# A change to a kernel

A Trainium2 kernel in raw Bass. Each change is traced through the code before it is run; then its result is given, and at the end why.

## The inputs

From the reference program:

~~~python
kernel_name = 'mk_xattn_ffn_d4_seqx_r4_7f59fb'
~~~

The reference program's inputs, by name, type and shape:

~~~text
x: float32 [4, 512, 512]
ctx_1024: float32 [4, 512, 256]
fside_BxSx2_0: float32 [4, 512, 2]
L0_xattn_in_proj_w: float32 [512, 256]
L0_xattn_conv_w: float32 [512, 4]
L0_xattn_conv_b: float32 [512]
L0_xattn_x_proj_w: float32 [48, 512]
L0_xattn_dt_proj_w: float32 [512, 16]
L0_xattn_dt_proj_b: float32 [512]
L0_xattn_A_log: float32 [512, 16]
L0_xattn_D: float32 [512]
L0_ffn_gate_W_packed: int32 [4096, 256]
L0_ffn_gate_scales: float32 [4096, 16]
L0_ffn_up_W_packed: int32 [4096, 256]
L0_ffn_up_scales: float32 [4096, 16]
L0_ffn_down_W_packed: int32 [512, 2048]
L0_ffn_down_scales: float32 [512, 128]
L1_xattn_Wq: float32 [512, 512]
L1_xattn_Wkv: float32 [256, 1024]
L1_xattn_Wout: float32 [512, 512]
L1_xattn_bout: float32 [512]
L1_ffn_w_gate: float32 [2048, 512]
L1_ffn_w_up: float32 [2048, 512]
L1_ffn_w_down: float32 [512, 2048]
L2_xattn_Wq: float32 [128, 256]
L2_xattn_bq: float32 [128]
L2_xattn_Wk: float32 [128, 256]
L2_xattn_bk: float32 [128]
L2_ffn_w1: float32 [2048, 512]
L2_ffn_g1: float32 [512]
L2_ffn_w2: float32 [2048, 512]
L2_ffn_g2: float32 [512]
L2_ffn_w3: float32 [512, 2048]
L2_ffn_g3: float32 [2048]
L3_xattn_in_proj_w: float32 [512, 256]
L3_xattn_conv_w: float32 [512, 1, 4]
L3_xattn_conv_b: float32 [512]
L3_xattn_x_proj_w: float32 [48, 512]
L3_xattn_dt_proj_w: float32 [512, 16]
L3_xattn_dt_proj_b: float32 [512]
L3_xattn_A_log: float32 [512, 16]
L3_xattn_D: float32 [512]
L3_ffn_W_gate: float32 [16, 512]
L3_ffn_W_qkv: float32 [1536, 512]
~~~

## The kernel

This version passes the check below. Parts that the changes do not touch are left out, as marked.

~~~python
from contextlib import ExitStack
import numpy as np
import concourse.bass as bass
from concourse import mybir
F32 = mybir.dt.float32
BF16 = mybir.dt.bfloat16
F16 = mybir.dt.float16
F32R = mybir.dt.float32r
I32 = mybir.dt.int32
ALU = mybir.AluOpType
ACT = mybir.ActivationFunctionType
AX = mybir.AxisListType
P = 128
B, L, D = 4, 512, 512
# ... lines 15 to 17 left out
KD = D // P
# ... lines 19 to 23 left out
        self.eng, self.sem, self.n, self.base = eng, sem, 0, 0
# ... lines 25 to 35 left out
        self.nc, self.ctx, self.count = nc, ctx, 0
# ... lines 37 to 39 left out
        self.ident = self.sb("ident", [P, P])
# ... lines 41 to 48 left out
    def sem(self, name):
        return self.nc.alloc_semaphore(name)
# ... lines 51 to 56 left out
        self.EB, self.R, self.N, self.TAPS = in_w.shape[0] // P, dt_w.shape[1], a_log.shape[1], conv_w.shape[1]
# ... lines 58 to 82 left out
def stage_start(chip, x, ctx_dram, weights):
    nc = chip.nc
    X, ctxT, ident = chip.X, chip.ctxT, chip.ident
    with ExitStack() as st:
        cn = chip.sb("ctx_rows", [P, NT, C], F32, st)
        pt = chip.ps("ctx_pt", [P, 2, 4, P], F32, st)
        s_c = chip.sem("start_ctx")
# ... lines 90 to 93 left out
        def _(sp):
            sp.dma_start(cn[:], ctx_dram.rearrange("b (t p) c -> p (b t) c", p=P)).then_inc(s_c, 16)
# ... lines 96 to 99 left out
        def _(pool):
            pool.memset(ident[:], 0.0).then_inc(s_one, 1)
# ... lines 102 to 105 left out
        def _(pe):
            pe.wait_ge(s_id, 1)
            pe.wait_ge(s_c, 16)
# ... lines 109 to 125 left out
        def _(dve):
            dve.wait_ge(s_id, 1)
            dve.tensor_copy(chip.identb[:], ident[:]).then_inc(s_idb, 1)
# ... lines 129 to 181 left out
def stage_mamba(chip, name, bc_dram, weights, then=None, given=None):
    nc, X, XN, ctxT, ident = chip.nc, chip.X, chip.XN, chip.ctxT, chip.ident
    EB, R, N, TAPS, W = weights.EB, weights.R, weights.N, weights.TAPS, weights.W
    EH = EB // 2
    FIRST, NB = 1 if given else 0, B + 1 if then else B
    NU = 2 * N
    with ExitStack() as st:
        def sb(n, shape, dt=F32):
            return chip.sb(f"{name}_{n}", shape, dt, st)
        def sem(n):
            return chip.sem(f"{name}_{n}")
        in_T, x_T, dt_T = sb("in_T", [P, KC, EB * P]), sb("x_T", [P, EB, W]), sb("dt_T", [R, EB * P])
        a_in, a_neg = weights.a_in, sb("a_neg", [P, EB, N])
        parked, bc_parked = then[1:] if then else given if given else (None, None)
# ... lines 196 to 200 left out
        xdbl, positive = sb("xdbl", [W, L]), XN[:, 3 * TB:4 * TB, :]
        u, delta, du = ([sb(f"{n}{i}", [P, EB, L]) for i in range(2)] for n in ("u", "delta", "du"))
        NH, NA, ND = 4, 3, 4
        dB = [sb(f"dB{i}", [P, EH, L])[:] for i in range(2)]
# ... lines 205 to 211 left out
        ps_y, ps_w = chip.ps(name + "_y", [P, EH, L], F32, st), chip.ps(name + "_w", [P, 2, L], F32, st)
# ... lines 213 to 216 left out
        def owned(n):
            return sum(own(i) for i in range(n))
# ... lines 219 to 221 left out
        s_wg, s_wgc, s_diag, s_park = sem("reweigh"), sem("reweigh_copied"), sem("diagonals"), sem("parked")
        s_given, s_gu = [sem(f"given{h}") for h in range(2)], sem("given_u")
        s_a, s_skip, s_pad = sem("a"), sem("skip"), sem("padded")
        s_x, s_xin, s_conv, s_u = sem("x_proj_in"), sem("xin"), sem("conv"), sem("u")
# ... lines 226 to 232 stand in the diff
        s_ad, s_ap = sem("added_first"), sem("added_second")
        s_z, s_y0, s_yt, s_add = sem("gate"), sem("y_start"), sem("y_transposed"), sem("added")
        s_yz = [sem("gated_first"), sem("gated_second")]
# ... lines 236 to 242 stand in the diff
        REWEIGH_LAG = 1 if given else 3
        DIAGONALS = {(0, 3 + e): e for e in range(EB)} if given else {(2, 20 + e): e for e in range(EB)} if then else {}
        def project_at(b):
            return (3, 4, 5, 6) if b < FIRST else PROJECT
# ... lines 247 to 253 stand in the diff
            for k in range(NU):
                here = []
                if b and k in TURN:
                    here.append(("turn", b - 1, TURN.index(k)))
                here += [("reweigh", b, i) for i in REWEIGH.get((b, k), ())]
                if b + 1 < NB:
                    if k in project_at(b):
                        here.append(("project", b + 1, project_at(b).index(k)))
                    if k in CONV:
                        here.append(("conv", b + 1, CONV.index(k)))
                    if k == XDBL:
# ... lines 265 to 270 stand in the diff
        PLACE = {item: n for n, item in enumerate(ITEMS)}
        def bank(*item):
            return ps_w[:, PLACE[item] % 2, :]
        @block.sync
        def _(sp):
            def park_or_load(i, h):
                part = parked[i][:, h * EH:(h + 1) * EH, :]
                here = (u, delta, du)[i][0][:, h * EH:(h + 1) * EH, :]
                if given:
                    sp.dma_start(here, part).then_inc(s_given[h] if i else s_gu, 16)
                else:
                    sp.dma_start(part, here).then_inc(s_park, 16)
# ... lines 283 to 290 left out
            if given:
# ... lines 292 to 301 left out
                    park_or_load(i, 1)
            for b in range(NB):
                if b >= FIRST:
                    sp.wait_ge(s_dblc, b + 1)
# ... lines 306 to 312 stand in the diff
                    sp.wait_ge(s_park, 96)
                    break
                if then and b == 1:
                    sp.wait_ge(s_wt, 1)
# ... lines 317 to 320 left out
        def first_weights(pe):
            pe.wait_ge(weights.s_rows, weights.ROWS)
            for k in range(KC):
                for e in range(EB):
                    m = pe.transpose(ps_w[:, k, e * P:(e + 1) * P], in_rows[:, e, k * P:(k + 1) * P], ident[:])
            for e in range(EB):
                m = pe.transpose(ps_y[:, 0, e * W:(e + 1) * W], x_rows[:, e * P:(e + 1) * P], ident[0:W, 0:W])
                m = pe.transpose(ps_y[0:R, 1, e * P:(e + 1) * P], dt_rows[:, e, :], ident[:])
            m.then_inc(s_wt, 1)
            pe.wait_ge(s_wc, 3)
            pe.wait_ge(s_skip, EB)
            pe.wait_ge(s_diag, EB * TAPS)
            pe.wait_ge(s_pad, 2)
# ... lines 334 to 340 stand in the diff
            def free_bank(n):
                if n < 2:
                    return
                kind, b, i = ITEMS[n - 2]
                if kind == "reweigh":
                    pe.wait_ge(s_wgc, i + 1)
                elif kind == "project":
                    pe.wait_ge(s_xin, b * EB + i + 1)
                elif kind == "conv":
                    pe.wait_ge(s_u, b * EB + i + 1)
                elif kind == "xdbl":
# ... lines 352 to 357 stand in the diff
                out = bank(kind, b, i)
                free_bank(PLACE[kind, b, i])
                if kind == "reweigh":
                    pe.wait_ge(nxt.s_rows, nxt.ROWS)
                    for e in range(EB):
                        cols = slice(e * P, (e + 1) * P)
                        if i < KC:
                            m = pe.transpose(out[:, cols], in_rows[:, e, i * P:(i + 1) * P], ident[:])
                        elif i == KC:
                            m = pe.transpose(out[:, e * W:(e + 1) * W], x_rows[:, cols], ident[0:W, 0:W])
                        else:
                            m = pe.transpose(out[0:R, cols], dt_rows[:, e, :], ident[:])
                    m.then_inc(s_wg, 1)
                elif kind == "project":
                    if i == 0 and b >= (FIRST if given else B):
# ... lines 373 to 376 left out
                    m.then_inc(s_x, 1)
                elif kind == "conv":
                    pe.wait_ge(s_xin, b * EB + i + 1)
                    if given:
                        pe.wait_ge(s_pad, 2)
                        pe.wait_ge(s_diag, EB * TAPS)
                    elif b == B:
# ... lines 384 to 386 left out
                    m.then_inc(s_conv, 1)
                elif kind == "xdbl":
                    pe.wait_ge(s_u, (b + 1) * EB)
                    for e in range(EB):
                        m = pe.matmul(out[0:W], x_T[:, e, :], u[b % 2][:, e, :], start=(e == 0), stop=(e == EB - 1))
                    m.then_inc(s_dbl, 1)
# ... lines 393 to 398 stand in the diff
                    for e in range(EB):
                        m = pe.transpose(out[:, e * P:(e + 1) * P], gate(b)[:, e, i * P:(i + 1) * P], ident[:])
                    m.then_inc(s_yt, 1)
            def y_start(b, h, j):
                if 2 * b + h:
                    pe.wait_ge(s_yz[j], 2 * b + h)
                elif given:
# ... lines 406 to 408 left out
                pe.matmul(ps_y[:, j, :], skip[:, h * EH + j, :], u[b % 2][:, h * EH + j, :],
                          start=True, stop=True).then_inc(s_y0, 1)
            def add_dve(n):
                pe.wait_ge(s_hd, n + 1)
                pe.matmul(ps_y[:, 0, :], ident[:], HD[n % NH], start=False, stop=True,
                          skip_group_check=True).then_inc(s_ad, 1)
            def add_pool(n):
# ... lines 416 to 419 left out
                pe.matmul(ps_y[:, 1, :], ident[:], HP[n % NH], start=False, stop=True,
                          skip_group_check=True).then_inc(s_ap, 1)
            for item in ITEMS[:BEFORE]:
# ... lines 423 to 440 left out
            for item in ITEMS[-TB:]:
                work(*item)
        @block.scalar
        def _(act):
# ... lines 445 to 451 stand in the diff
                act.copy(in_T[:], ps_w[:, 0:KC, :]).then_inc(s_wc, 1)
                act.copy(x_T[:], ps_y[:, 0, 0:EB * W].rearrange("p (e w) -> p e w", e=EB)).then_inc(s_wc, 1)
                act.copy(dt_T[:], ps_y[0:R, 1, :]).then_inc(s_wc, 1)
            act.wait_ge(s_pad, 2)
            def reweigh(b, i):
                act.wait_ge(s_wg, i + 1)
                out = bank("reweigh", b, i)
                if i < KC:
                    act.copy(in_T[:, i, :], out).then_inc(s_wgc, 1)
                elif i == KC:
                    act.copy(x_T[:], out[:, 0:EB * W].rearrange("p (e w) -> p e w", e=EB)).then_inc(s_wgc, 1)
                else:
                    act.copy(dt_T[:], out[0:R]).then_inc(s_wgc, 1)
            def copy_in(b, e):
                act.wait_ge(s_x, b * EB + e + 1)
                if b:
                    act.wait_ge(s_err, b)
                    act.wait_ge(s_conv, b * EB)
                act.copy(xin[:, e, TAPS - 1:], bank("project", b, e)).then_inc(s_xin, 1)
            def silu(b, e):
                act.wait_ge(s_conv, b * EB + e + 1)
# ... lines 473 to 479 stand in the diff
            def gates(b):
                act.wait_ge(norm.s_sh, 1)
                if b >= 2:
                    act.wait_ge(s_yt, TB * (b - 1))
# ... lines 484 to 487 left out
            def copy_xdbl(b):
                act.wait_ge(s_dbl, b + 1)
                if b > FIRST:
                    act.wait_ge(s_bcd, 16 * (b - FIRST))
                    act.wait_ge(s_dt, b * EB)
                act.copy(xdbl[:], bank("xdbl", b, 0)[0:W]).then_inc(s_dblc, 1)
# ... lines 494 to 500 stand in the diff
                               bias=small(b)[:, e, TAPS + 1:TAPS + 2]).then_inc(s_relu, 1)
            def exp_part(b):
                act.wait_ge(s_ab, (b + 1) * EB)
                act.wait_ge(s_conv, (b + 1) * EB)
                act.activation(xin[:, :, TAPS - 1:], delta[b % 2][:], ACT.Exp, scale=-1.0).then_inc(s_e, 1)
# ... lines 506 to 511 stand in the diff
                for e in range(EB):
                    silu(0, e)
                copy_xdbl(0)
                for e in range(EB):
                    step(0, e)
# ... lines 517 to 524 stand in the diff
                    if b < FIRST and k % N == 0:
                        act.wait_ge(s_given[k // N], 32)
                    if k == SILU[0]:
                        gates(b)
                    for i in REWEIGH.get((b, k - REWEIGH_LAG), ()):
                        reweigh(b, i)
                    if b + 1 < NB:
                        if k - LAG in project_at(b):
                            copy_in(b + 1, project_at(b).index(k - LAG))
                        if k in SILU:
                            for e in range(2):
                                silu(b + 1, 2 * SILU.index(k) + e)
                        if k - LAG == XDBL:
                            copy_xdbl(b + 1)
                        if k - LAG in STEP:
                            step(b + 1, STEP.index(k - LAG))
                        if k == EXP:
# ... lines 542 to 547 stand in the diff
                            act.wait_ge(s_sc, i - NA + 1)
                        act.activation(dA[:, i % NA, :], delta[b % 2][:, e, :], ACT.Exp,
# ... lines 550 to 575 stand in the diff
                    if n >= ND:
                        pool.wait_ge(s_sc, 2 * (n - ND + 1))
                    pool.tensor_tensor(dB[n % ND][:], du[b % 2][:, h * EH:(h + 1) * EH, :],
                                       BC[n % NS][:, 0:1, :].broadcast_to([P, EH, L]), ALU.mult).then_inc(s_dB, 1)
# ... lines 580 to 584 left out
        def _(dve):
            ch = Chain(dve, s_c)
# ... lines 587 to 589 left out
            def diagonals(e, values):
                for k in range(TAPS):
                    dve.tensor_scalar(taps[:, e, k, :], ident[:], values[:, e, k:k + 1], None, ALU.mult).then_inc(s_diag, 1)
            dve.wait_ge(weights.s_small, weights.SMALL)
            for e in range(EB):
                dve.tensor_scalar(skip[:, e, :], ident[:], weights.small[:, e, TAPS + 2:TAPS + 3], None,
                                  ALU.mult).then_inc(s_skip, 1)
# ... lines 597 to 604 stand in the diff
                ex, t = xin[:, :, TAPS - 1:], du[b % 2]
# ... lines 606 to 618 stand in the diff
                dve.wait_ge(s_z, EB * (b + 1))
                at = gate(b)[:, h * EH + j, :]
                dve.tensor_tensor(at, at, ps_y[:, j, :], ALU.mult).then_inc(s_yz[j], 1)
            def add_y(b, t):
                dve.wait_ge(s_yt, b * TB + t + 1)
                at = X[:, b * TB + t, :]
                dve.tensor_tensor(at, at, bank("turn", b, t), ALU.add).then_inc(s_add, 1)
            def first_scan(n):
# ... lines 627 to 631 left out
                dve.tensor_tensor_scan(ps_H[:], dA[:, 2 * n % NA, :], dB[n % ND][:, 0, :], 0.0,
                                       ALU.mult, ALU.add).then_inc(s_sc, 1)
            def second_scan(n, out):
# ... lines 635 to 637 left out
                elif n >= NH:
                    dve.wait_ge(s_ap, n - NH + 1)
                dve.tensor_tensor_scan(out, dA[:, (2 * n + 1) % NA, :], dB[n % ND][:, 1, :], 0.0,
                                       ALU.mult, ALU.add).then_inc(s_sc, 1)
# ... lines 642 to 648 left out
                dve.wait_ge(s_sc, 2 * n + 2)
                if n >= NH:
                    dve.wait_ge(s_ap, n - NH + 1)
                dve.tensor_tensor(HP[n % NH], ps_H[:], BC[n % NS][:, 1, :], ALU.mult).then_inc(s_ho, 1)
# ... lines 653 to 659 stand in the diff
                        norm.inverse(dve)
                    if (b, k) in DIAGONALS:
                        if then:
                            dve.wait_ge(nxt.s_small, nxt.SMALL)
                            dve.wait_ge(s_conv, B * EB)
                        diagonals(DIAGONALS[b, k], nxt.small)
                    if k % N in GATED and b * 2 + k // N:
                        gated(b * 2 + k // N - 1, GATED.index(k % N))
                    if b and k - 2 in TURN:
                        add_y(b - 1, TURN.index(k - 2))
# ... lines 670 to 677 stand in the diff
                        first_product(n)
                        second_scan(n, ps_H[:])
                        second_product(n)
                    else:
                        second_scan(n, HP[n % NH])
                        first_product(n)
            for j in range(EH):
# ... lines 685 to 687 left out
def transpose_norm(chip, name, xnT, preload=lambda sp: None):
    XN, ident = chip.XN, chip.ident
    with ExitStack() as st:
# ... lines 691 to 698 left out
        def _(pe):
            for t in range(NT):
                if t >= 8:
                    pe.wait_ge((s_a, s_d)[t % 2], (t - 8) // 2 + 1)
                for k in range(width):
                    m = pe.transpose(pt[:, t % 8, k * P:(k + 1) * P], XN[:, t, k * P:(k + 1) * P], ident[:])
                m.then_inc(s_t, 1)
        @block.scalar
        def _(act):
            for t in range(0, NT, 2):
                act.wait_ge(s_t, t + 1)
                act.copy(xnT[:, :, t * P:(t + 1) * P],
# ... lines 711 to 719 left out
def split_norm_transposed(chip, name, high, low, preload):
    XN, ident = chip.XN, chip.ident
    with ExitStack() as st:
# ... lines 723 to 728 left out
        def bank(t):
            return pt[:, t % 8, :].rearrange("p (k t) -> p k t", k=KD)
# ... lines 731 to 734 left out
        def _(pe):
            for t in range(NT):
# ... lines 737 to 739 left out
                for k in range(KD):
                    m = pe.transpose(pt[:, t % 8, k * P:(k + 1) * P], XN[:, t, k * P:(k + 1) * P], ident[:])
                m.then_inc(s_t, 1)
        @block.scalar
        def _(act):
            norm.root(act)
            norm.odd_rows(act)
            for t in range(NT):
                act.wait_ge(s_t, t + 1)
                act.activation(at(high, t), bank(t), ACT.Copy, scale=X_UP).then_inc(s_h, 1)
# ... lines 750 to 758 left out
def stage_ffn4(chip, name, parked, ternary, gate_w, gate_s, up_w, up_s, down_w, down_s):
    nc, X, XN, ctxT, ident = chip.nc, chip.X, chip.XN, chip.ctxT, chip.ident
    F = gate_w.shape[0]
    G = F // 512
# ... lines 763 to 767 left out
    with ExitStack() as st:
        def sb(n, shape, dt=F32):
            return chip.sb(f"{name}_{n}", shape, dt, st)
        def sem(n):
            return chip.sem(f"{name}_{n}")
# ... lines 773 to 777 left out
        def load(sp, g, first=False):
# ... lines 779 to 810 left out
        s_g, s_u, s_gel, s_int, s_dn = sem("gate"), sem("up"), sem("gelu"), sem("inter"), sem("down")
# ... lines 812 to 822 left out
        TURN_INTO = {(g, q): (g * 14 - 14 + 2 * (q - 9), 2) for g in range(1, G - 1) for q in range(9, SLOTS)}
# ... lines 824 to 828 left out
        def _(sp):
# ... lines 830 to 845 left out
            for g in range(G):
                for q in range(SLOTS):
# ... lines 848 to 852 left out
                    z, count = TURN_INTO.get((g, q), (0, 0))
# ... lines 854 to 863 left out
        def dve_decode(dve, g, step, parked_wait=False):
# ... lines 865 to 878 left out
            elif op == 2:
                dve.wait_ge(s_code, 2 * unit + 2)
                dve.tensor_scalar(sgn[i], sign[i], -0.25, 1.0, ALU.mult, ALU.add).then_inc(s_sgn, 1)
            elif op == 3:
                dve.tensor_scalar(mag[i][:], code, 2.0, -8.0, ALU.mult, ALU.add).then_inc(s_mag, 1)
            elif op == 4:
                dve.wait_ge(s_mag, 3 * unit + 1)
                dve.scalar_tensor_tensor(out=mag[i][:], in0=code, scalar=-2.0, in1=mag[i][:],
                                         op0=ALU.add, op1=ALU.max).then_inc(s_mag, 1)
# ... lines 888 to 891 left out
        def normed_scales(dve, g, gb, m):
# ... lines 893 to 900 left out
            dve.tensor_scalar(inv[:], power[:].bitcast(I32), -1.0, float((254 + W_UP) << 23), ALU.mult,
                              ALU.add).then_inc(s_pow, 1)
# ... lines 903 to 926 left out
        def _(pe):
            pe.sem_inc(s_dn, 2)
# ... lines 929 to 952 left out
            def group(g, gb, prepare, first=False):
                for q in range(SLOTS):
# ... lines 955 to 977 left out
                    product(ps_u[:], gb, 1, cols, toks).then_inc(s_u, 1)
# ... lines 979 to 991 left out
        def _(act):
            act.sem_inc(s_gel, 1)
            act.sem_inc(s_wt, 2)
            def group(g, gb, prepare, first=False):
                for q in range(SLOTS):
# ... lines 997 to 1012 left out
                    act.copy(ih[q % 2][:], inter).then_inc(s_ih, 1)
# ... lines 1014 to 1027 left out
        def _(pool):
            pool.sem_inc(s_V, 2)
# ... lines 1030 to 1053 left out
        def _(dve):
            dve.sem_inc(s_int, 1)
            dve.sem_inc(s_fold, 1)
            dve.sem_inc(s_lo, 2)
            dve.memset(ones[:], 1.0).then_inc(s_one, 1)
            def fold(g, tc):
# ... lines 1060 to 1063 left out
                dve.tensor_tensor(x, x, ps_acc[:], ALU.add).then_inc(s_fold, 1)
            def thresholds(j):
# ... lines 1066 to 1070 left out
                dve.tensor_scalar(th[:, j, 0:1], mean, small, factor, ALU.add, ALU.mult).then_inc(s_thr, 1)
# ... lines 1072 to 1087 left out
            def group(g, gb, prepare, first=False):
                for q in range(SLOTS):
                    n = g * SLOTS + q
                    dve.wait_ge(s_u, n + 1)
# ... lines 1092 to 1108 left out
                    if 1 <= g <= NT3 and q == 1:
                        dve.wait_ge(s_abs, PIECES * g)
                        dve.tensor_reduce(psum1[:, g - 1:g], part[:, g - 1, :], AX.X, ALU.add).then_inc(s_p1, 1)
                    if 1 <= g <= NT3 and q == 3:
                        thresholds(g - 1)
                    z, count = TURN_INTO.get((g, q), (0, 0))
# ... lines 1115 to 1136 left out
def stage_mix(chip, name, wq, bq, wk, bk):
    nc, X, XN, ctxT, ident = chip.nc, chip.X, chip.XN, chip.ctxT, chip.ident
    DH = wq.shape[0]
    with ExitStack() as st:
        def sb(n, shape, dt=F32):
            return chip.sb(f"{name}_{n}", shape, dt, st)
        def sem(n):
            return chip.sem(f"{name}_{n}")
# ... lines 1145 to 1154 left out
        s_qk, s_qc, s_e, s_top, s_exp, s_inv, s_att = (sem(n) for n in (
# ... lines 1156 to 1170 left out
        def _(pe):
            pe.sem_inc(s_t, 1)
# ... lines 1173 to 1185 left out
            with pe.Fori(0, B) as b:
# ... lines 1187 to 1193 left out
                for r in range(TB):
                    pe.matmul(ps_e[:, r, :], qkT[:, 0, r * P:(r + 1) * P], qkT[:, 1, :],
                              start=True, stop=True).then_inc(s_e, 1)
# ... lines 1197 to 1210 left out
        def _(act):
            act.sem_inc(s_tc, 2)
            act.wait_ge(s_w, 1)
            act.copy(wT[:].rearrange("p i k d -> p (i k d)"), ps_t[:, 0, 0:4 * DH]).then_inc(s_wc, 1)
# ... lines 1215 to 1230 left out
        def _(dve):
            dve.sem_inc(s_f, 2)
# ... lines 1233 to 1235 left out
            with dve.Fori(0, B) as b:
                for r in range(TB):
                    dve.wait_ge(s_e, b * TB + r + 1)
# ... lines 1239 to 1244 left out
                for l in range(TB):
                    dve.wait_ge(s_o, b * TB + l + 1)
                    x = X[:, bass.ds(b * TB + l, 1), :].rearrange("p o d -> p (o d)")
                    dve.tensor_tensor(x, x, ps_o[:, l % 2, :], ALU.add).then_inc(s_f, 1)
# ... lines 1249 to 1272 left out
    def load(self, sp, u, part=None):
# ... lines 1274 to 1285 left out
def attention_core(chip, name, hs, first, add, spare, out=None, parked=None, restore=None):
    nc, X, XN, ident, identb = chip.nc, chip.X, chip.XN, chip.ident, chip.identb
# ... lines 1288 to 1290 left out
    G = P // VP
    HH = H // 2
    NB = 3
    UB = U // B
    dst = X if add else XN
    with ExitStack() as st:
        def sb(n, shape, dt=F32):
            return chip.sb(f"{name}_{n}", shape, dt, st)
        def sem(n):
            return chip.sem(f"{name}_{n}")
# ... lines 1301 to 1310 left out
        NR = 3
# ... lines 1312 to 1315 left out
        def ps_m(n):
            bank = ps_a[0:2 * HH, (TB * HH * (n + 1) + (2 * G if n + 1 < 2 * U else 0)) % NR, 0:TB * P // 2]
# ... lines 1318 to 1348 left out
        def _(sp):
            def load(u):
                if u >= NB:
                    sp.wait_ge(s_pv, 2 * UG * (u - NB + 1) + 2)
                buffers[u % NB].load(sp, u)
            def max_rows(u, hh):
# ... lines 1355 to 1358 left out
                sp.dma_start(qS[u % NB][0][ROWS:R0, hh * HH:(hh + 1) * HH, :], hs.m[u, hh]).then_inc(s_ml, 16)
# ... lines 1360 to 1373 left out
        def _(pool):
# ... lines 1375 to 1385 left out
            pool.wait_ge(s_one, 2 * NB)
# ... lines 1387 to 1400 left out
        def _(pe):
# ... lines 1402 to 1410 left out
            def A(u, g, half, e, j):
# ... lines 1412 to 1415 left out
                if half == 0 and e == 0:
                    pe.wait_ge(s_in[i], 16 * NIN * (u // NB + 1))
# ... lines 1418 to 1490 left out
            pe.sem_inc(s_pv, 2)
            pe.sem_inc(s_yt, 1)
            if hs.causal:
                pe.wait_ge(s_mask, 2)
            for u in range(-1, U):
                if u == 0:
                    pe.wait_ge(s_one, 2 * NB)
# ... lines 1498 to 1510 left out
        def _(act):
# ... lines 1512 to 1517 left out
            def copy_group(g):
                act.wait_ge(s_pv, 2 * (g + 1) + 2)
                act.wait_ge(s_yt, g + 1)
                act.copy(yT[:], ps_v[:]).then_inc(s_yc, 1)
# ... lines 1522 to 1527 left out
            def copy_max(n):
# ... lines 1529 to 1531 left out
                act.copy(mrow[n % 2][:], ps_m(n).rearrange("p q t -> p (q t)")).then_inc(s_mc, 1)
            act.sem_inc(s_exp, NR)
# ... lines 1534 to 1547 left out
        def _(dve):
            dve.sem_inc(s_red, NR)
            dve.sem_inc(s_norm, 1)
# ... lines 1551 to 1559 left out
            def norm(u, ug):
# ... lines 1561 to 1563 left out
                dve.wait_ge(s_inv, (2 if add else 1) * g + 1)
# ... lines 1565 to 1567 left out
                if add:
                    dve.tensor_tensor(y[:], heads_y[:, :, :, 0:hd], f, ALU.mult).then_inc(s_inv, 1)
                    dve.wait_ge(s_inv, 2 * g + 2)
                    dve.tensor_tensor(out, out, y[:], ALU.add).then_inc(s_norm, 1)
# ... lines 1572 to 1597 left out
def rope_tables(chip, name, pos, freq, cosT, sinT, preload):
    nc, ident = chip.nc, chip.ident
# ... lines 1600 to 1602 left out
    with ExitStack() as st:
        def sb(n, shape, dt=F32):
            return chip.sb(f"{name}_{n}", shape, dt, st)
        def sem(n):
            return chip.sem(f"{name}_{n}")
# ... lines 1608 to 1612 left out
        s_ld, s_t, s_pc, s_a, s_ac, s_c, s_r = (sem(n) for n in ("ld", "t", "pos", "angle", "ac", "chain", "reduced"))
# ... lines 1614 to 1631 left out
        def _(act):
            act.wait_ge(s_t, 1)
            act.copy(posT[:], ps[0:A]).then_inc(s_pc, 1)
# ... lines 1635 to 1657 left out
def stage_attention(chip, name, hs, pos, freq, wq, wkv, wout, bout):
    nc, X, XN, ctxT, ident = chip.nc, chip.X, chip.XN, chip.ctxT, chip.ident
# ... lines 1660 to 1669 left out
    with ExitStack() as st:
        def sb(n, shape, dt=F32, c=st):
            return chip.sb(f"{name}_{n}", shape, dt, c)
        def sem(n):
            return chip.sem(f"{name}_{n}")
# ... lines 1675 to 1698 left out
        ITEMS = [(w, b, g) for b in range(B) for g in range(KD) for w in "qk"]
        block = st.enter_context(nc.Block())
        @block.sync
        def _(sp):
# ... lines 1703 to 1721 left out
            for i in range(2):
                sp.wait_ge(s_st[i], 16 * len(ITEMS) // 2)
# ... lines 1724 to 1774 left out
        def _(pool):
            for i in range(2):
                pool.memset(vrow[i][:, :, hs.hd:V], 1.0).then_inc(s_one, 1)
            for n in range(len(ITEMS)):
# ... lines 1779 to 1781 left out
                pool.tensor_tensor(rb[i][:], ra[i][:], rb[i][:], ALU.add).then_inc(s_ro, 1)
# ... lines 1783 to 1785 left out
        def _(act):
            act.wait_ge(s_one, 2)
            def copy_raw(n):
# ... lines 1789 to 1792 left out
                act.copy(raw[n % 2][:], ps[:, n % 2, :]).then_inc(s_raw, 1)
            copy_raw(0)
            for n in range(len(ITEMS)):
# ... lines 1796 to 1801 left out
                act.copy(parts[i][:, 0, :], rb[i][:]).then_inc(s_p1, 1)
                act.wait_ge(s_r1, n + 1)
                act.copy(parts[i][:, 1, :], ra[i][:]).then_inc(s_p2, 1)
# ... lines 1805 to 1814 left out
def out_projection(chip, name, wout, bout, s_back):
    nc, X = chip.nc, chip.X
    with ExitStack() as st:
# ... lines 1818 to 1838 left out
        def _(pool):
            pool.wait_ge(s_w, 32)
            pool.wait_ge(s_back, 16 * B)
            for t in range(NT):
                pool.tensor_tensor(X[:, t, :], X[:, t, :], bias[:], ALU.add).then_inc(s_b, 1)
        @block.vector
        def _(dve):
            for t in range(NT):
                dve.wait_ge(s_b, t + 1)
                dve.wait_ge(s_o, t + 1)
                dve.tensor_tensor(X[:, t, :], X[:, t, :], ps[:, t % 4, :], ALU.add).then_inc(s_f, 1)
def stage_routed_attention(chip, name, hs, w_gate, w_qkv, out):
    nc, X, XN, ident = chip.nc, chip.X, chip.XN, chip.ident
# ... lines 1852 to 1855 left out
    with ExitStack() as st:
        def sb(n, shape, dt=F32):
            return chip.sb(f"{name}_{n}", shape, dt, st)
        def sem(n):
            return chip.sem(f"{name}_{n}")
        wT, gT = sb("wT", [P, KD, 3 * D]), sb("gT", [P, KD, NH])
        with ExitStack() as s2:
# ... lines 1863 to 1866 left out
            s_w, s_t, s_c = sem("w"), sem("wt"), sem("wc")
# ... lines 1868 to 1873 left out
            def _(pe):
                pe.wait_ge(s_w, 32)
                for r in range(3 * KD):
                    if r >= 4:
                        pe.wait_ge(s_c, r - 3)
# ... lines 1879 to 1881 left out
                pe.wait_ge(s_c, 3 * KD - 3)
# ... lines 1883 to 1891 left out
            def _(act):
                norm.root(act)
                norm.odd_rows(act)
                for r in range(3 * KD):
                    act.wait_ge(s_t, r + 1)
                    act.copy(wT[:, :, r * P:(r + 1) * P],
                             ps[:, r % 4, :].rearrange("p (k n) -> p k n", k=KD)).then_inc(s_c, 1)
                act.wait_ge(s_t, 3 * KD + 1)
                act.copy(gT[:].rearrange("p k n -> p (k n)"), ps[:, 0, 0:KD * NH]).then_inc(s_c, 1)
# ... lines 1901 to 1913 left out
        s_g, s_ch, s_top, s_e = sem("g"), sem("chain"), sem("gtop"), sem("gexp")
# ... lines 1915 to 1918 left out
        ITEMS = [(b, g) for b in range(B) for g in range(KD + 1)]
        block = st.enter_context(nc.Block())
        @block.tensor
        def _(pe):
# ... lines 1923 to 1931 left out
            for b in range(B):
                for g in range(KD + 1):
                    n = b * (KD + 1) + g
                    if g < KD:
# ... lines 1936 to 1949 left out
                        if g:
# ... lines 1951 to 1954 left out
                            pe.transpose(ps_k[:, turn % TB * P:(turn % TB + 1) * P], kv[turn % 2][:, 0, 0:hd],
                                         ident[:]).then_inc(s_kt, 1)
                    else:
                        turn = b * TB + TB - 1
                        pe.wait_ge(s_kvr, turn + 1)
                        pe.transpose(ps_k[:, (TB - 1) * P:], kv[turn % 2][:, 0, 0:hd], ident[:]).then_inc(s_kt, 1)
# ... lines 1961 to 1967 left out
        def _(dve):
# ... lines 1969 to 1976 left out
            dve.wait_ge(s_e, 1)
# ... lines 1978 to 1987 left out
            def select(t):
# ... lines 1989 to 2000 left out
                dve.tensor_reduce(kv[i][:, :, 0:hd], sel[i][:].rearrange("p j h d -> p j d h"), AX.X,
                                  ALU.add).then_inc(s_kvr, 1)
# ... lines 2003 to 2017 left out
        def _(act):
            for b in range(B):
                act.wait_ge(s_gr, b + 1)
                act.copy(gate_rows[:, b, :], ps_kv[0:NH, b // 2, b % 2, :]).then_inc(s_gc, 1)
            act.wait_ge(s_top, 1)
            act.activation(gate[:], gate[:], ACT.Exp).then_inc(s_e, 1)
            for n, (b, g) in enumerate(ITEMS):
# ... lines 2025 to 2033 left out
                act.copy(parts[i][0:rows, 0, :], src).then_inc(s_p1, 1)
                act.wait_ge(s_r1, n + 1)
                act.copy(parts[i][0:rows, 1, :], rest[i][0:rows]).then_inc(s_p2, 1)
        @block.sync
        def _(sp):
# ... lines 2039 to 2056 left out
            for i in range(2):
                sp.wait_ge(s_st[i], 16 * len(ITEMS) // 2)
# ... lines 2059 to 2081 left out
def ternary_weights(chip, name, mats, first, wT, wscale, gained, peak, squares):
    nc = chip.nc
    with ExitStack() as st:
        def sb(n, shape, dt=F32):
            return chip.sb(f"{name}_{n}", shape, dt, st)
        def sem(n):
            return chip.sem(f"{name}_{n}")
# ... lines 2089 to 2099 left out
        s_ch, s_ln, s_t, s_cp = sem("chain"), sem("ln"), sem("t"), sem("copied")
# ... lines 2101 to 2133 left out
        def _(act):
            def copy(n):
                m, c, g = n // 16, n // 4 % 4, n % 4
                act.wait_ge(s_t, n + 1)
                if m < 2:
                    dst = wT[m][:, g, c * 512:(c + 1) * 512].rearrange("p (j k) -> p j k", j=4)
                else:
                    dst = wT[m][:, 4 * g:4 * g + 4, c * P:(c + 1) * P]
                act.copy(dst, ps[:, n % 4, 0:512].rearrange("p (j k) -> p j k", j=4)).then_inc(s_cp, 1)
# ... lines 2143 to 2150 left out
            if gained:
                act.wait_ge(s_ch, 4)
                act.activation(tmp[:, 3, :], tmp[:, 1, :], ACT.Ln).then_inc(s_ln, 1)
# ... lines 2154 to 2172 left out
        def _(dve):
# ... lines 2174 to 2203 left out
            if gained:
                dve.wait_ge(s_ln, 1)
# ... lines 2206 to 2208 left out
def quantised_input(chip, name, gained, wscale, m, squares, xqT, gsc):
# ... lines 2210 to 2216 left out
        return sum(pooled(i) for i in range(n))
    with ExitStack() as st:
        def sb(n, shape, dt=F32):
            return chip.sb(f"{name}_{n}", shape, dt, st)
        def sem(n):
            return chip.sem(f"{name}_{n}")
# ... lines 2223 to 2228 left out
        s_c, s_r, s_t, s_cp = sem("chain"), sem("r"), sem("t"), sem("copied")
# ... lines 2230 to 2237 left out
        def _(act):
# ... lines 2239 to 2241 left out
            for t in range(NT):
                for j in range(NX):
                    n = t * NX + j
                    act.wait_ge(s_t, n + 1)
                    act.copy(xqT[j][:, t], ps[:, n % 4, 0:D].rearrange("p (k t) -> p k t", k=KD)).then_inc(s_cp, 1)
# ... lines 2247 to 2256 left out
        def rounded(eng, n):
# ... lines 2258 to 2260 left out
            eng.tensor_scalar(xq[n % RING][:], r1[n % RING][:], MAGIC, -MAGIC, ALU.add, ALU.add).then_inc(
# ... lines 2262 to 2300 left out
def stage_bitffn(chip, name, mats, first, gains=None):
# ... lines 2302 to 2306 left out
    with ExitStack() as st0:
# ... lines 2308 to 2320 left out
        def sem(n):
            return chip.sem(f"{name}_{n}")
# ... lines 2323 to 2337 left out
        s_g, s_u, s_sig, s_h = sem("gate"), sem("up"), sem("act"), sem("h")
        s_hg, s_ss, s_rt, s_c, s_q = sem("h_gained"), sem("squares"), sem("root"), sem("chain"), sem("quantised")
# ... lines 2340 to 2349 left out
        def _(pe):
            pe.sem_inc(s_ht, 2)
            pe.sem_inc(s_d, 2)
            def gate_up(t):
                for c in range(NC):
                    n = t * NC + c
                    pe.wait_ge(s_sig, n + 1)
                    for m, (bank, sem_, j) in enumerate(((ps_g, s_g, 0), (ps_u, s_u, NX - 1))):
# ... lines 2358 to 2363 left out
                        i.then_inc(sem_, 1)
# ... lines 2365 to 2389 left out
        def _(act):
            act.sem_inc(s_sig, 2)
            act.sem_inc(s_hc, 1)
# ... lines 2393 to 2409 left out
            def copy_h(t, p):
                act.wait_ge(s_ht, t + 3)
                act.wait_ge(s_d, t + 1)
                act.copy(hqT[p][:], ps_h[:]).then_inc(s_hc, 1)
            if gains:
                act.wait_ge(s_ep, 1)
                act.sem_inc(s_ss, 1)
# ... lines 2417 to 2445 left out
        def _(dve):
            dve.sem_inc(s_h, 2)
# ... lines 2448 to 2531 left out
def build(nc, a, out):
    with ExitStack() as ctx:
        chip = Chip(nc, ctx)
        bc = nc.dram_tensor("bc_rows", (B, 32, L), F32).ap()
        ready = [nc.dram_tensor(f"ready_{n}", (P, 4, L), F32).ap() for n in ("u", "delta", "du")]
        bc_ready = nc.dram_tensor("bc_ready", (32, L), F32).ap()
# ... lines 2538 to 2555 left out
        with ExitStack() as held:
            chip.run(stage_mamba, "m3", bc, ScanWeights(chip, "m3", held, *mamba_args(a, "L3")),
                     given=(ready, bc_ready))
# ... lines 2559 to 2627 left out
~~~

## The check

Each version is built for the chip and then run in the instruction-level simulator with its race detector on. The run must end, and the outputs must be finite and agree with the reference within bounds. A version can fail by a data race, a semaphore race, a deadlock, NaN or inf, wrong values, a read of memory that it has not written, or a refusal by the build. The simulator fills memory that was never written with NaN and refuses most reads of bytes that still belong to an earlier tile. The race detector takes semaphore waits and drains, with what follows from them, as order. Queue order serves between TensorE's matmuls and transposes, except in the row-tile case below; on another engine it does not order a compute instruction's write after an earlier compute instruction's read, whatever the distance. It also counts as data races, when nothing orders them, two engines on one PSUM bank and 32-partition quadrant, reads included; two matmuls from different row tiles of one tiling mode into one bank and quadrant; and two Pool instructions in which different Q7 cores both read or both write the same 16 partitions, the cores being counted from each operand's start partition. A wait on an engine's compute instruction covers its earlier compute instructions. Most reads of SBUF or PSUM bytes last written under another tensor's name are refused, padding included.

## Change 1, to the kernel above

~~~diff
--- before.py
+++ after.py
@@ -226,7 +226,7 @@
         s_dbl, s_dblc, s_bcd = sem("xdbl"), sem("xdbl_copied"), sem("bc_stored")
         s_relu = sem("relu")
         s_dt, s_ab, s_e, s_ln = sem("dt"), sem("dt_abs"), sem("dt_exp"), sem("dt_ln")
-        s_c, s_err, s_log, s_del, s_du = sem("dve_chain"), sem("log_error"), sem("log"), sem("delta"), sem("du")
+        s_c, s_err, s_sum, s_del, s_du = sem("dve_chain"), sem("log_error"), sem("summed"), sem("delta"), sem("du")
         s_bc = [sem(f"bc_loaded{i}") for i in range(NS)]
         s_dA, s_dB, s_sc = sem("dA"), sem("dB"), sem("scanned")
         s_hd, s_hp, s_ho = sem("product_dve"), sem("product_pool"), sem("product_own")
@@ -236,7 +236,7 @@
         block = st.enter_context(nc.Block())
         GATED = (1, 3)
         PROJECT, TURN, CONV, XDBL, STEP = (0, 1, 2, 3), (5, 6, 11, 12), (7, 8, 9, 10), 13, (16, 17, 18, 19)
-        SILU, EXP, LOG, ERROR, ADD_ERROR, DELTA = (10, 13), 23, 24, 24, 26, 28
+        SILU, EXP, LOG, ERROR, SUM = (10, 13), 22, 23, 23, (23, 24, 25, 26)
         LAG = 3
         ROOT, INVERSE = 5, 7
         REWEIGH = {(0, 1): (0, 1), (0, 2): (2, 3)} if given else {(2, 22 + i): (i,) for i in range(4)} if then else {}
@@ -247,7 +247,7 @@
         ITEMS = []
         if not given:
             ITEMS += [("project", 0, e) for e in range(EB)] + [("conv", 0, e) for e in range(EB)]
-            ITEMS += [("xdbl", 0, 0)] + [("step", 0, e) for e in range(EB)]
+            ITEMS += [("xdbl", 0, 0)] + [("step", 0, e) for e in range(EB)] + [("sum", 0, e) for e in range(EB)]
         BEFORE = len(ITEMS)
         AT = {}
         for b in range(B):
@@ -265,6 +265,8 @@
                         here.append(("xdbl", b + 1, 0))
                     if k in STEP:
                         here.append(("step", b + 1, STEP.index(k)))
+                    if k in SUM:
+                        here.append(("sum", b + 1, SUM.index(k)))
                 AT[b, k] = here
                 ITEMS += here
         ITEMS += [("turn", B - 1, t) for t in range(TB)]
@@ -306,7 +308,8 @@
                     sp.dma_start(bc_parked if b == B else bc_dram[b], xdbl[R:W, :]).then_inc(s_bcd, 16)
                     sp.wait_ge(s_bcd, 16 * (b + 1 - FIRST))
                 if b == B:
-                    sp.wait_ge(s_du, NB)
+                    sp.wait_ge(s_du, NB * EB)
+                    sp.wait_ge(s_del, NB * EB)
                     for i in range(3):
                         for h in range(2):
                             park_or_load(i, h)
@@ -334,7 +337,7 @@
         @block.tensor
         def _(pe):
             if given:
-                for sem_, count in ((s_x, EB), (s_conv, EB), (s_dbl, 1), (s_dt, EB)):
+                for sem_, count in ((s_x, EB), (s_conv, EB), (s_dbl, 1), (s_dt, EB), (s_sum, EB)):
                     pe.sem_inc(sem_, count)
             else:
                 first_weights(pe)
@@ -352,6 +355,9 @@
                     pe.wait_ge(s_dblc, b + 1)
                 elif kind == "step":
                     pe.wait_ge(s_relu, b * EB + i + 1)
+                elif kind == "sum":
+                    pe.wait_ge(s_del, b * EB + i + 1)
+                    pe.wait_ge(s_du, b * EB + i + 1)
                 else:
                     pe.wait_ge(s_add, b * TB + i + 1)
             def work(kind, b, i):
@@ -393,6 +399,13 @@
                 elif kind == "step":
                     pe.wait_ge(s_dblc, b + 1)
                     pe.matmul(out, dt_T[:, i * P:(i + 1) * P], xdbl[0:R, :], start=True, stop=True).then_inc(s_dt, 1)
+                elif kind == "sum":
+                    pe.wait_ge(s_relu, (b + 1) * EB)
+                    pe.wait_ge(s_ln, b + 1)
+                    pe.wait_ge(s_err, b + 1)
+                    pe.matmul(out, ident[:], delta[b % 2][:, i, :], start=True, stop=False)
+                    pe.matmul(out, ident[:], du[b % 2][:, i, :], start=False, stop=False)
+                    pe.matmul(out, ident[:], positive[:, i, :], start=False, stop=True).then_inc(s_sum, 1)
                 else:
                     for j in range(EH):
                         pe.wait_ge(s_yz[j], 2 * (b + 1))
@@ -445,7 +458,7 @@
             act.wait_ge(weights.s_small, weights.SMALL)
             act.activation(a_neg[:], a_in[:], ACT.Exp).then_inc(s_a, 1)
             if given:
-                for sem_, count in ((s_xin, EB), (s_u, EB), (s_dblc, 1), (s_ab, EB), (s_relu, EB), (s_e, 1), (s_ln, 1)):
+                for sem_, count in ((s_xin, EB), (s_u, EB), (s_dblc, 1), (s_ab, EB), (s_relu, EB), (s_e, 1), (s_ln, 1), (s_del, EB)):
                     act.sem_inc(sem_, count)
             else:
                 act.wait_ge(s_wt, 1)
@@ -473,7 +486,7 @@
                 if b == B:
                     act.wait_ge(nxt.s_small, nxt.SMALL)
                 if b >= 2:
-                    act.wait_ge(s_du, b - 1)
+                    act.wait_ge(s_du, (b - 1) * EB)
                     act.wait_ge(s_y0, EB * (b - 1))
                 act.activation(u[b % 2][:, e, :], bank("conv", b, e), ACT.Silu,
                                bias=small(b)[:, e, TAPS:TAPS + 1]).then_inc(s_u, 1)
@@ -494,7 +507,7 @@
             def step(b, e):
                 act.wait_ge(s_dt, b * EB + e + 1)
                 if b:
-                    act.wait_ge(s_del, b)
+                    act.wait_ge(s_sum, b * EB)
                 act.activation(delta[b % 2][:, e, :], bank("step", b, e), ACT.Abs,
                                bias=small(b)[:, e, TAPS + 1:TAPS + 2]).then_inc(s_ab, 1)
                 act.activation(positive[:, e, :], bank("step", b, e), ACT.Relu,
@@ -506,6 +519,10 @@
             def log_part(b):
                 act.wait_ge(s_e, b + 1)
                 act.activation(delta[b % 2][:], xin[:, :, TAPS - 1:], ACT.Ln, bias=1.0).then_inc(s_ln, 1)
+            def copy_sum(b, e):
+                act.wait_ge(s_sum, b * EB + e + 1)
+                act.wait_ge(s_du, b * EB + e + 1)
+                act.copy(delta[b % 2][:, e, :], bank("sum", b, e)).then_inc(s_del, 1)
             if not given:
                 for e in range(EB):
                     copy_in(0, e)
@@ -517,8 +534,10 @@
                 exp_part(0)
                 log_part(0)
                 norm.root(act)
+                for e in range(EB):
+                    copy_sum(0, e)
             for b in range(B):
-                act.wait_ge(s_del, b + 1)
+                act.wait_ge(s_del, (b + 1) * EB)
                 for k in range(NU):
                     if given and b == 0 and k == ROOT:
                         norm.root(act)
@@ -542,6 +561,8 @@
                             exp_part(b + 1)
                         if k == LOG:
                             log_part(b + 1)
+                        if k - LAG in SUM:
+                            copy_sum(b + 1, SUM.index(k - LAG))
                     for j in range(EH):
                         i, e = 2 * (b * NU + k) + j, k // N * EH + j
                         if i >= NA:
@@ -550,26 +571,15 @@
                                        scale=a_neg[:, e, k % N:k % N + 1]).then_inc(s_dA, 1)
         @block.gpsimd
         def _(pool):
-            def add_error(b):
-                pool.wait_ge(s_ln, b + 1)
-                pool.wait_ge(s_err, b + 1)
-                pool.tensor_tensor(delta[b % 2][:], delta[b % 2][:], du[b % 2][:], ALU.add).then_inc(s_log, 1)
             def product(n):
                 if own(n):
                     return
                 pool.wait_ge(s_sc, 2 * n + 2)
                 pool.tensor_tensor(HP[n % NH], HP[n % NH], BC[n % NS][:, 1, :], ALU.mult).then_inc(s_hp, 1)
-            if given:
-                pool.sem_inc(s_log, 1)
-            else:
-                add_error(0)
             for b in range(B):
                 for k in range(NU):
-                    if b + 1 < NB:
-                        if k == ADD_ERROR:
-                            add_error(b + 1)
                     n, h = b * NU + k, k // N
-                    pool.wait_ge(s_du, b + 1)
+                    pool.wait_ge(s_du, b * EB + (h + 1) * EH)
                     if b < FIRST and k % N == 0:
                         pool.wait_ge(s_given[h], 32)
                     pool.wait_ge(s_bc[n % NS], 16 * (n // NS + 1))
@@ -597,8 +607,8 @@
                 if not given:
                     diagonals(e, weights.small)
             if given:
-                for sem_ in (s_err, s_del, s_du):
-                    dve.sem_inc(sem_, 1)
+                for sem_, count in ((s_err, 1), (s_du, EB)):
+                    dve.sem_inc(sem_, count)
             dve.wait_ge(s_pad, 2)
             norm.moments(dve)
             def log_error(b):
@@ -606,13 +616,10 @@
                 dve.wait_ge(s_e, b + 1)
                 ch.step(dve.tensor_scalar(t[:], ex, 1.0, -1.0, ALU.add, ALU.add))
                 dve.tensor_tensor(t[:], ex, t[:], ALU.subtract).then_inc(s_err, 1)
-            def softplus(b):
-                dve.wait_ge(s_log, b + 1)
-                dve.wait_ge(s_relu, (b + 1) * EB)
-                dve.tensor_tensor(delta[b % 2][:], delta[b % 2][:], positive, ALU.add).then_inc(s_del, 1)
-                dve.wait_ge(s_del, b + 1)
-                dve.wait_ge(s_u, (b + 1) * EB)
-                dve.tensor_tensor(du[b % 2][:], delta[b % 2][:], u[b % 2][:], ALU.mult).then_inc(s_du, 1)
+            def times_u(b, e):
+                dve.wait_ge(s_sum, b * EB + e + 1)
+                dve.wait_ge(s_u, b * EB + e + 1)
+                dve.tensor_tensor(du[b % 2][:, e, :], bank("sum", b, e), u[b % 2][:, e, :], ALU.mult).then_inc(s_du, 1)
             def gated(half, j):
                 b, h = half // 2, half % 2
                 dve.wait_ge((s_ad, s_ap)[j], (half + 1) * N)
@@ -653,7 +660,8 @@
             if not given:
                 log_error(0)
                 norm.inverse(dve)
-                softplus(0)
+                for e in range(EB):
+                    times_u(0, e)
             for b in range(B):
                 for k in range(NU):
                     if given and b == 0 and k == INVERSE:
@@ -670,8 +678,8 @@
                     if b + 1 < NB:
                         if k == ERROR:
                             log_error(b + 1)
-                        if k == DELTA:
-                            softplus(b + 1)
+                        if k - 1 in SUM:
+                            times_u(b + 1, SUM.index(k - 1))
                     n = b * NU + k
                     first_scan(n)
                     if own(n):
~~~

### Trace

1. The diff, in order.
- `s_log` becomes `s_sum`.
- EXP and LOG move to 22 and 23, and ERROR to 23. ADD_ERROR and DELTA go, and SUM = (23, 24, 25, 26) arrives.
- Four "sum" items per batch enter ITEMS, using the two `ps_w` banks.
- SP's parking waits for `s_du` and `s_del` at NB*EB.
- PE pre-increments `s_sum` when given. `free_bank` and `work` gain the sum case, three fp32 matmuls each.
- ACT pre-increments `s_del`. `silu` and `step` get new waits, and `copy_sum` writes `delta`.
- Pool loses `add_error` and waits for `s_du` by half.
- DVE loses `softplus` and gains `times_u`, which reads a PSUM bank and writes `du`.

2. Shapes and legality. The uses `in_T` [P, KC, EB*P] copied from banks of 512, and `PROJECT` with four entries, give EB = 4, EH = 2 and TB = 4. `positive[:, i, :]` is [P, 512], as are `delta[..][:, i, :]` and `out`, so each output is exactly one 2 KiB bank. `ident` is fp32, and `add_dve` already multiplies by it. The products have start True, then False, then False with stop, back to back on PE in one bank. No other `first_mm` can fall between them; `ps_y` is in other banks. `times_u` has one PSUM input and one SBUF input, which VectorE may take. There are no new allocations.

3. Is the value right? The old result was (ln + err) + relu. The PSUM group adds delta, du and positive in the same order in fp32. `times_u` multiplies that sum by u, and `copy_sum` puts it in delta. Every partition of the operands is written, so the zeros of `ident` meet no unwritten bytes. The values agree.

4. Are the matmul's inputs complete? positive needs all Relus: `pe.wait_ge(s_relu, (b + 1) * EB)`. The log overwrites delta: `s_ln` at b+1. The correction in du: `s_err` at b+1. For b=0 these are 4, 1, 1. For b=4 they are 20, 5, 5. When given, batch 0 has no items, while the pre-increments of 4, 1 and 1 make batch 1 wait for 8, 2, 2. Closed.

5. Can `times_u` or `copy_sum` overwrite something still being read? `times_u(b, e)` writes du slice e after `s_sum` b*4+e+1, which sits on the third matmul and covers the second one's read. `copy_sum` writes delta slice e after the same count. The matmuls of e+1 read other slices. The earlier DVE write of du passes through `s_err`, PE and `s_sum`, so that pair is ordered too.

6. Do ACT and DVE meet on one bank? Both read `bank("sum", b, e)`. `copy_sum` waits `s_du` b*EB+e+1, so DVE's read has finished. For e=0, b=1 that is 5, met only by `times_u(1, 0)`. DVE on e+1 beside ACT on e uses the other bank if the places are adjacent. In the reweigh region the sequence is r0 r1 s0 r2 s1 r3 s2 s3, places 0 to 7 relative: s0, s1 and s2 share parity.

7. Does that parity hurt? s1 is written only after `free_bank` for place n-2, which is s0, by its `s_del` and `s_du`. ACT therefore has finished s0 before s1 exists for DVE. r2 waits for r1, r3 for r2, s2 for s1, and s3 for r3 by `s_wgc` 4. Every reuse of a bank waits for all its readers.

8. Does the ring stall at b=2? PE at k=24 needs r1 and s0 drained, both by ACT at k=26. ACT gets there after the dA of k=25, whose largest wait is `s_sc` for scans through step 23 of that batch. DVE's step 23 needs HD/HP slots freed by the adds of step 19. The issue place of the adds in lines 423 to 440 is left out; PE has passed step 23's iteration, so a lag of up to four steps suffices. PE at 25 needs ACT at 27, and at 26 ACT at 28, the same distance. `times_u` for s0 is at DVE k=24 and needs PE k=23, where s0 waits r0 from ACT k=25, which needs scans through step 22. No cycle appears.

9. An ordinary batch. `step` 3 runs at ACT k=22, before the `k == EXP` test in the same pass. Log is at 23, and DVE's `log_error` is at 23 after `s_e`. PE sum 0 at 23 waits for those. DVE runs `times_u` at 24 to 27, ACT `copy_sum` at 26 to 29. PE sum 2 at 25 waits for copy 0 at ACT 26. All 29 and below lie under NU = 32, given N=16, which the "bc_rows" size of 32 rows fits.

10. The prologue. ACT does steps, exp, log, `norm.root`, then copies. DVE does `log_error(0)`, `norm.inverse`, then `times_u(0, e)`. PE's sums 0 and 1 wait for Relu 2 and 3, already issued; sum 2 needs copy 0, which needs product 0. This progresses. The root uses moments, which DVE issued earlier.

11. Replaced waits on ACT. `silu(b, e)` rewrites u[b%2], whose reader was `times_u(b-2, ·)`: (b-1)*EB counts exactly through batch b-2, 4 at b=2. y_start's reads are held by `s_y0`. `step(b)` rewrites positive, last read by the sums of b-1: `s_sum` b*EB. It also rewrites delta[b%2]: its sum matmuls precede that count, and its dA reads of b-2 precede scans awaited through `s_sc`. The copy itself was awaited by `act.wait_ge(s_del, (b + 1) * EB)`.

12. Does Pool see a half-made du? For h=0 the wait is b*4+2, slices 0 and 1; for h=1 b*4+4, slices 2 and 3. Its read is exactly those slices. `log_error(b+1)` writes the other parity, last read by Pool for batch b-1. Those dB fed scans of b-1, which DVE completed, so the order exists.

13. Do dA reads see delta? ACT waits its own `s_del` at (b+1)*4 before the batch, and when given batch 0 adds `s_given` 32. The pre-increments are by the engine that later increments: PE for `s_sum`, ACT for `s_del`, DVE for `s_du`. No second incrementer makes a count ambiguous.

14. Parking at b=4: SP waits `s_du` 20 and `s_del` 20. The stores read u[0], delta[0], du[0]; u[0] was complete before `times_u`. Nothing later writes them. The removed `s_log` has no printed user left.

15. Forecast: no fault in the printed lines. The riskiest new access is the read of one PSUM bank by DVE and ACT, closed by `act.wait_ge(s_du, b * EB + e + 1)` and by the two waits in `free_bank`. The remaining doubt is the placement of the adds on PE in lines left out, which would have to lag by more than four steps to close a cycle.

Verdict before the run: it passes the check (chance of passing: 86 in 100).

### Result

The version passed the check. It also gave the right result on a Trainium2 chip.

## Why change 1 passed

A near version failed with a data race:

~~~text
PsumBankConflict: PSUM bank conflict (core 0): DVE READ(m0_w) and the earlier Activation READ(m0_w) both use PSUM bank 3, partitions 0-31, and nothing orders them: the earlier instruction is Activation instruction #33 and engine DVE is only synchronized with Activation instructions through #32.
Prior Instruction I-1888 : ACT TensorCopy wait:S[m0_summed]>=1 out=[dt.float32@m0_delta0_set:[[2048, 128], [1, 512]]] in=[dt.float32@m0_w_set+512:[[1024, 128], [1, 512]]]  update:S[m0_delta]++1
[cut]
~~~

From that version to this one:

~~~diff
--- before.py
+++ after.py
@@ -522,4 +522,5 @@
             def copy_sum(b, e):
                 act.wait_ge(s_sum, b * EB + e + 1)
+                act.wait_ge(s_du, b * EB + e + 1)
                 act.copy(delta[b % 2][:, e, :], bank("sum", b, e)).then_inc(s_del, 1)
             if not given:
~~~

The easiest break is the bank that both DVE and ACT read. For each "sum" item, `times_u` reads `bank("sum", b, e)` on DVE and `copy_sum` reads it on ACT. The message counts two engines' unordered reads of one bank as a conflict. The Trainium skill's PSUM page states the same for the chip: ScalarE-read with VectorE-read in one bank and quadrant raises `PSUM_COLLISION`.

The near version lacked only `act.wait_ge(s_du, b * EB + e + 1)` in `copy_sum`. Both readers then waited for the same `s_sum` count, and the other wait in `times_u`, on `s_u`, covers only an earlier ACT instruction, so nothing ordered the two reads. Its message shows an ACT copy with `S[m0_summed]>=1`, writing `m0_delta0` from `m0_w_set+512`. That is e = 0 of batch 0: four project, four conv, one xdbl and four step items put `("sum", 0, 0)` at place 13, an odd place, so it takes the second `ps_w` bank. The DVE reader is likely `times_u(0, 0)`, since the printed part of the message gives no DVE instruction.

In this version, ACT reads item e of batch b only after `s_du` reaches b*EB+e+1, which `times_u(b, e)` supplies on completing. PE refills the bank only after `free_bank` has waited for both `s_del` and `s_du`. DVE waits for `s_sum` from PE's last matmul. Every pair of accesses to the bank is therefore ordered.

The trace in hindsight. The forecast was right. Step 6 decided it, with step 7 covering the refill.

Step 8 is false at "whose largest wait is `s_sc` for scans through step 23": with `NA` = 3 and local k = 25, j = 1, the wait is 2*25+1-3+1 = 49, so it also needs the first scan of step 24. "needs scans through step 22" is false likewise: k = 24 gives 47, including the first scan of step 23. DVE's sum 0 product at k = 24 still needs only PE's k = 23, so these errors create no cycle.

Steps 8 and 15 rest on left-out lines for the adds, step 10 for `norm`, and step 12 for the scan waits. The pass settles for this version the doubt about a stall. Why the left-out add placement suffices remains unshown.

To carry over. When a PSUM result gains a second reader on another engine, check for a wait that orders the two reads, and check that the next TensorE write waits for both readers.
